# A change to a kernel

A Trainium2 kernel in raw Bass. Each change is traced through the code before it is run; then its result is given, and at the end why.

## The kernel

This version passes the check below. Parts that the changes do not touch are left out, as marked.

~~~python
from contextlib import ExitStack
import numpy as np
import concourse.bass as bass
from concourse import mybir
F32 = mybir.dt.float32
F32R = mybir.dt.float32r
BF16 = mybir.dt.bfloat16
I32 = mybir.dt.int32
U32 = mybir.dt.uint32
ALU = mybir.AluOpType
ACT = mybir.ActivationFunctionType
AX = mybir.AxisListType
P = 128
HD = 16
QB = 4
ROW = 260
COL_TOKEN, COL_EXPERT, COL_MEAN, COL_RSTD = 256, 257, 258, 259
NOWHERE = 1 << 30
EPS = 1e-5
RING = 20
GP = 2
W1R = 10
W1C = 192
LAG = 6
DEEP = 4
AT_ONCE = 8
FIRST_PAGES = 40
SCALE = HD ** -0.5
HI_LO = ((0, 0), (0, 1), (1, 0))
ROUND = 1.5 * 2.0 ** 30
C_IDENT, C_TRI, C_MASK, C_SEL, C_DOWN, C_TOKEN, C_ONE = 0, 128, 256, 258, 262, 294, 298
C_ALL = 299
def constants():
    c = np.zeros((P, C_ALL), np.float32)
    p = np.arange(P)
    c[:, C_IDENT:C_IDENT + P] = np.eye(P)
    c[:, C_TRI:C_TRI + P] = p[:, None] < p[None, :]
    c[:, C_MASK:C_MASK + 2] = p[:, None] // HD % 2 == np.arange(2)
    c[:, C_SEL:C_SEL + 4] = -1.0 * (p[:, None] % 32 == np.arange(4))
    c[:, C_DOWN:C_DOWN + 32] = 32 - np.arange(32)
    c[:, C_TOKEN:C_TOKEN + QB] = p[:, None] + P * np.arange(QB)
    c[64, C_ONE] = 1.0
    return c
def build(nc, x, ctxT, wq, wk, wv, wo, bq, bk, bv, bo, wr, rb, w1, w2, consts, out):
    NB = x.shape[0]
    D = x.shape[2]
    NQ = NB // QB
    E = wr.shape[2]
    HID = w2.shape[0] - 1
    TOKENS = NB * P
    PAGES = -(-(TOKENS // P + E) // RING) * RING
    x_q = x.rearrange("(q b) t d -> q t b d", b=QB)
    out_rows = out.rearrange("b t d -> (b t) d")
    pages = nc.dram_tensor("pages", (PAGES * P, ROW), F32).ap()
    page_view = pages.rearrange("(n p) c -> p n c", p=P)
    ctx = ExitStack()
    with ctx:
        def sb(name, shape, dt=F32):
            return ctx.enter_context(nc.sbuf_tensor(name, [P] + shape, dt))
        def ps(name):
            return ctx.enter_context(nc.psum_tensor(name, [P, 512], F32))
        def sem(name):
            return ctx.enter_context(nc.semaphore(name))
# ... lines 64 to 75 left out
        xs = sb("xs", [4, QB, D])
        row = sb("row", [4, QB, ROW])
        xn, xn2 = sb("xn", [QB, D]), sb("xn2", [QB, D])
        xnT = sb("xnT", [2, 2, QB * P], F32R)
# ... lines 80 to 83 left out
        qM = qk[:, 0:4096].rearrange("p (a m c t) -> p a m c t", a=2, m=2, c=2)
        kT = qk[:, 4096:6144].rearrange("p (a c t) -> p a c t", a=2, c=2)
        qMh = qM.bitcast(BF16).rearrange("p a m c (t w) -> p a m c t w", w=2)[:, :, :, :, :, 1]
        kTh = kT.bitcast(BF16).rearrange("p a c (t w) -> p a c t w", w=2)[:, :, :, :, 1]
        arena = sb("arena", [8192])
        pt = arena[:, 0:4096].rearrange("p (a g i k) -> p a g i k", a=2, g=4, i=4)
        vs = arena[:, 4096:8192].rearrange("p (a u h d) -> p a u h d", a=2, u=QB, h=16)
        wraw = arena[:, 0:6 * D].rearrange("p (w i d) -> p w i d", w=3, i=2)
        mx, mxT = sb("mx", [P], BF16), sb("mxT", [P], BF16)
        tr, inv, nrm, aT = sb("tr", [512]), sb("inv", [16]), sb("nrm", [2 * P]), sb("aT", [2, P])
        st1, ag1, rs1, nm1 = sb("st1", [QB, 6]), sb("ag1", [2, QB, 2]), sb("rs1", [2, QB]), sb("nm1", [2, QB])
        sq2 = sb("sq2", [2])
        lgs, lg = sb("lgs", [P]), sb("lg", [QB, E])
        top, eq, idx = sb("top", [QB]), sb("eq", [QB, E]), sb("idx", [QB])
        hot = sb("hot", [QB, E], BF16)
        rks, fits, slots_old = sb("rks", [(QB + 1) * E]), sb("fits", [QB, E]), sb("slots_old", [QB, E])
        rank, total = rks[:, 0:QB * E].rearrange("p (u e) -> p u e", u=QB), rks[:, QB * E:(QB + 1) * E]
        room, nxt, fresh, need, zer = (sb(n, [E]) for n in ("room", "nxt", "fresh", "need", "zer"))
        run = sb("run", [2, E])
        ends, step_d, grew, shift_d = (sb(n, [E]) for n in ("ends", "step_d", "grew", "shift_d"))
        t1 = sb("t1", [QB, E])
        slot, slot_i = sb("slot", [QB]), sb("slot_i", [QB], U32)
        tok, expert = sb("tok", [QB]), sb("expert", [QB])
        empty = sb("empty", [ROW])
        w2s = sb("w2s", [E, D])
        w1s = qk[:, 0:E * (2 * HID + 1)].rearrange("p (e h) -> p e h", e=E)
        pr = arena[:, 0:RING * ROW].rearrange("p (n c) -> p n c", c=ROW)
        at_pn = RING * ROW
        pn = arena[:, at_pn:at_pn + DEEP * D].rearrange("p (n c) -> p n c", c=D)
        at_pT = at_pn + DEEP * D
        pnT = arena[:, at_pT:at_pT + DEEP * 2 * P].rearrange("p (n t) -> p n t", n=DEEP)
        at_hT = at_pT + DEEP * 2 * P
        hT = arena[:, at_hT:at_hT + DEEP * P].rearrange("p (n t) -> p n t", n=DEEP)
        at_tab = at_hT + DEEP * P
        table = arena[0:1, at_tab:at_tab + PAGES].bitcast(I32)
        w1p = xs[:, :, :, :].rearrange("p q u d -> p (q u d)")[:, 0:W1R * W1C].rearrange("p (n c) -> p n c", c=W1C)
        own_expert = "the program writes 0 or an expert's number, 0 to E - 1, into every row of every page"
        sc = [ps(f"sc{g}") for g in range(4)]
        mb = [ps("m0"), ps("m1")]
        pA, pB = ps("pA"), ps("pB")
        m1h = mb[1][:, :].bitcast(BF16)
        names = """ld_c0 ld_c1 ld_cst ld_wk ld_wq ld_wv ld_b ld_wo ld_wr ld_w1 ld_w2 fill fill0 fill1 fill2 fill3
          pool_init dve_init cst_ready mask_ready wk_hi wq_hi wv_hi wk_lo wq_lo wv_lo w2_zero ex_init
          bvT_done bvT_out bo_done bo_out rbT_done rbp_out rb4_out
          S_done T_done PV_done O_done V_done proj_done mxT_done xnT_done xn2T_done lg_done lgT_done rk_done
          exp_out V_out proj_out xnT_out xn2T_out lgs_out rk_out xn_out xn2_out
          max_out mxT_out tr_out inv_out nrm_out aT_out x2_out sq_out stat1_out agg1_out xnTl_out
          lg_out top_out eq_out pick_out idx_out hot_out scan_out slot_out
          var1_out pow1_out mr1_out rstd1_out mean2_out sq2_out eps2_out var2_out pow2_out rstd2_out
          ctx_hi ctx_out xb_out tok_out expert_out meta_out
          need_out big_out fresh_out ends_out over_out fits_out old_out
          noff_out step_out fresh_slots all_slots grew_out shift_out nxt_old room_out nxt_out own_slots slot_int
          scattered table_in
          w1_out pn_out pT_done h_done y_done pT_out h_out po_out""".split()
        names += [f"ld_x{k}_{u}" for k in range(4) for u in range(QB)]
        names += [f"page_in{g}" for g in range(RING // GP)] + [f"wrote{g}" for g in range(RING // GP)]
        S = {n: sem(n) for n in names}
        def after(eng, name, per, q, k):
            eng.wait_ge(S[name], q * per + k + 1)
        block = ctx.enter_context(nc.Block())
        def live(q):
            return 0 <= q < NQ
        def back(s, u, n):
            d, v = divmod(u - n, QB)
            return s + d, v
        def proj_bank(q, n):
            return (pA, pB, mb[0], mb[1])[n] if q == 0 else pA
        def xnT_bank(q, h):
            return sc[2 + h] if q == 0 else pA
        def chunk_of(s, u):
            return (s + 2, 0) if u == 3 else (s + 1, u + 1)
        @block.sync
        def _(sp):
            def load_x(q, u):
                sp.dma_start(xs[:, q % 4, u], x[q * QB + u]).then_inc(S[f"ld_x{q % 4}_{u}"], 16)
            def load_ctx(q, c):
                if q >= 1:
                    after(sp, "ctx_out", 1, q - 1, 0)
                sp.dma_start(cT[:, c], ctxT[q, :, c]).then_inc(S[f"ld_c{c}"], 16)
            load_ctx(0, 0)
            load_ctx(0, 1)
            sp.dma_start(wraw[:, 1], wk).then_inc(S["ld_wk"], 16)
            for u in range(QB):
                load_x(0, u)
            sp.dma_start(cst[:, :], consts).then_inc(S["ld_cst"], 16)
            sp.dma_start(wraw[:, 2], wv).then_inc(S["ld_wv"], 16)
            sp.dma_start(wraw[:, 0], wq).then_inc(S["ld_wq"], 16)
            for dst, src in ((bq_s[:, :], bq), (bk_s[:, :], bk), (bv_s[:, :], bv), (bo_s[:, :], bo), (rb_s[:, :], rb)):
                sp.dma_start(dst, src).then_inc(S["ld_b"], 16)
            sp.dma_start(wo_s[:, :, :], wo).then_inc(S["ld_wo"], 16)
            for u in range(QB):
                load_x(1, u)
            sp.dma_start(wr_s[:, :, :], wr).then_inc(S["ld_wr"], 16)
            load_ctx(1, 0)
            load_ctx(1, 1)
# ... lines 179 to 182 left out
            for u in range(QB):
                load_x(3, u)
            sp.wait_ge(S["pool_init"], 6)
            sp.dma_start(page_view[:, 0:FIRST_PAGES, :],
                         empty[:, :].unsqueeze(1).to_broadcast([P, FIRST_PAGES, ROW])).then_inc(S["fill"], 16)
            load_ctx(3, 0)
            load_ctx(3, 1)
            for q in range(NQ):
                for u in range(QB):
                    after(sp, "x2_out", 4, q, u)
                    if u == 3 and q >= 2:
                        after(sp, "scattered", 64, q - 2, 63)
                    if live(q + 4):
                        load_x(q + 4, u)
                    n = FIRST_PAGES + 4 * q + u
                    if n < PAGES:
                        sp.dma_start(page_view[:, n, :], empty[:, :]).then_inc(S[f"fill{q % 4}"], 16)
                    if u == 3 and live(q + 4):
                        load_ctx(q + 4, 0)
                    if u == 0 and q >= 1 and live(q + 3):
                        load_ctx(q + 3, 1)
                if q == 1:
                    sp.dma_start(w2s[64:P, :, :], empty[64:P, 0:D].unsqueeze(1).to_broadcast([64, E, D])).then_inc(S["w2_zero"], 16)
                if q == 5:
                    sp.wait_ge(S["w2_zero"], 16)
                    sp.dma_start(w2s[0:HID + 1, :, :], w2).then_inc(S["ld_w2"], 16)
            after(sp, "T_done", 16, NQ - 1, 15)
            sp.dma_start(w1s, w1).then_inc(S["ld_w1"], 16)
            sp.wait_ge(S["scattered"], 64 * NQ)
            with nc.allow_non_contiguous_dma(reason="one word of each page"):
                sp.dma_start(table, pages.rearrange("(n p) c -> n p c", p=P)[:, 0, COL_EXPERT:COL_EXPERT + 1]
                             .rearrange("n c -> c n").bitcast(I32)).then_inc(S["table_in"], 16)
            for n in range(0, PAGES, GP):
                g = n % RING // GP
                if n >= RING:
                    sp.wait_ge(S[f"wrote{g}"], n // RING * (16 * GP))
                for k in range(GP):
                    sp.dma_start(pr[:, g * GP + k, :], page_view[:, n + k, :]).then_inc(S[f"page_in{g}"], 16)
            for g in range(RING // GP):
                sp.wait_ge(S[f"wrote{g}"], 16 * GP * (PAGES // RING))
        @block.gpsimd
        def _(pool):
            pool.memset(half[:, :], -0.5).then_inc(S["pool_init"], 1)
            pool.memset(mx[:, :], 0.0).then_inc(S["pool_init"], 1)
            for a in range(2):
                ins = pool.memset(vs[:, a, :, :, HD:2 * HD], 1.0)
            ins.then_inc(S["pool_init"], 1)
            pool.memset(empty[:, :], 0.0).then_inc(S["pool_init"], 1)
            pool.memset(room[:, :], 0.0)
            pool.memset(nxt[:, :], 0.0).then_inc(S["pool_init"], 1)
            pool.wait_ge(S["pool_init"], 5)
            pool.memset(empty[:, COL_TOKEN:COL_TOKEN + 1].bitcast(I32), NOWHERE).then_inc(S["pool_init"], 1)
            pool.wait_ge(S["pool_init"], 6)
            last_slot, last_token = pool.to_reg(PAGES * P - 1), pool.to_reg(TOKENS - 1)
            def rstd1(q):
                r, m, g = rs1[:, q % 2, :], nm1[:, q % 2, :], ag1[:, q % 2]
                after(pool, "agg1_out", 4, q, 3)
                if q >= 2:
                    after(pool, "xn_out", 2, q - 2, 1)
                pool.tensor_scalar(r, g[:, :, 1], EPS, None, ALU.add).then_inc(S["var1_out"], 1)
                after(pool, "var1_out", 1, q, 0)
                pool.tensor_tensor(r, r, half[:, :], ALU.pow).then_inc(S["pow1_out"], 1)
                after(pool, "pow1_out", 1, q, 0)
                pool.tensor_tensor(m, g[:, :, 0], r, ALU.mult).then_inc(S["mr1_out"], 1)
                after(pool, "mr1_out", 1, q, 0)
                pool.tensor_scalar(m, m, -1.0, None, ALU.mult).then_inc(S["rstd1_out"], 1)
            def rstd2(q, h):
                r, m = row[:, q % 4, 2 * h:2 * h + 2, COL_RSTD], row[:, q % 4, 2 * h:2 * h + 2, COL_MEAN]
                after(pool, "sq_out", 4, q, 2 * h + 1)
                pool.tensor_scalar(m, m, -1.0 / D, None, ALU.mult).then_inc(S["mean2_out"], 1)
                pool.tensor_scalar(r, r, EPS, None, ALU.add).then_inc(S["eps2_out"], 1)
                after(pool, "mean2_out", 2, q, h)
                pool.tensor_tensor(sq2[:, :], m, m, ALU.mult).then_inc(S["sq2_out"], 1)
                after(pool, "sq2_out", 2, q, h)
                after(pool, "eps2_out", 2, q, h)
                pool.tensor_tensor(r, r, sq2[:, :], ALU.subtract).then_inc(S["var2_out"], 1)
                after(pool, "var2_out", 2, q, h)
                pool.tensor_tensor(r, r, half[:, 0:2], ALU.pow).then_inc(S["pow2_out"], 1)
                after(pool, "pow2_out", 2, q, h)
                pool.tensor_tensor(m, m, r, ALU.mult).then_inc(S["rstd2_out"], 1)
            def add_bo(q):
                if q == 0:
                    pool.wait_ge(S["bo_out"], 1)
                after(pool, "xn_out", 2, q, 1)
                pool.tensor_tensor(xs[:, q % 4], xs[:, q % 4], bo_s[:, :].unsqueeze(1).to_broadcast([P, QB, D]),
                                   ALU.add).then_inc(S["xb_out"], 1)
            def split(q):
                for c in range(2):
                    pool.wait_ge(S[f"ld_c{c}"], q * 16 + 16)
                if q >= 2:
                    after(pool, "V_done", 4, q - 2, 3)
                pool.tensor_copy(cHi[:, q % 2], cT[:, :, :]).then_inc(S["ctx_hi"], 1)
                after(pool, "ctx_hi", 1, q, 0)
                pool.tensor_tensor(cLo[:, q % 2], cT[:, :, :], cHi[:, q % 2].bitcast(F32), ALU.subtract).then_inc(S["ctx_out"], 1)
            def meta(q):
                if q == 0:
                    pool.wait_ge(S["ld_cst"], 16)
                    pool.tensor_copy(tok[:, :], cst[:, C_TOKEN:C_TOKEN + QB]).then_inc(S["tok_out"], 1)
                after(pool, "idx_out", 1, q, 0)
                pool.tensor_scalar(expert[:, :], idx[:, :], -1.0, float(E), ALU.mult, ALU.add).then_inc(S["expert_out"], 1)
                after(pool, "tok_out", 1, q, 0)
                pool.tensor_copy(row[:, q % 4, :, COL_TOKEN].bitcast(I32), tok[:, :])
                after(pool, "expert_out", 1, q, 0)
                pool.tensor_copy(row[:, q % 4, :, COL_EXPERT].bitcast(I32), expert[:, :]).then_inc(S["meta_out"], 1)
                pool.tensor_scalar(tok[:, :], tok[:, :], float(QB * P), None, ALU.add).then_inc(S["tok_out"], 1)
            def each(t):
                return t[:, :].unsqueeze(1).to_broadcast([P, QB, E])
            def fresh_pages(q):
                after(pool, "rk_out", 1, q, 0)
                pool.tensor_tensor(need[:, :], total, room[:, :], ALU.subtract).then_inc(S["need_out"], 1)
                after(pool, "need_out", 1, q, 0)
                pool.tensor_scalar(fresh[:, :], need[:, :], (P - 1.0) / 2, ROUND, ALU.add, ALU.add).then_inc(S["big_out"], 1)
                after(pool, "big_out", 1, q, 0)
                pool.tensor_scalar(fresh[:, :], fresh[:, :], ROUND, None, ALU.subtract).then_inc(S["fresh_out"], 1)
                pool.tensor_tensor(fits[:, :, :], rank, each(room), ALU.subtract).then_inc(S["over_out"], 1)
                after(pool, "fresh_out", 1, q, 0)
                pool.tensor_tensor(ends[:, :], fresh[:, :], room[:, :], ALU.add).then_inc(S["ends_out"], 1)
                after(pool, "over_out", 1, q, 0)
                pool.tensor_scalar(fits[:, :, :], fits[:, :, :], 0.0, None, ALU.is_ge).then_inc(S["fits_out"], 1)
                pool.tensor_tensor(slots_old[:, :, :], rank, each(nxt), ALU.add).then_inc(S["old_out"], 1)
            def place(q):
                after(pool, "scan_out", 1, q, 0)
                after(pool, "ends_out", 1, q, 0)
                pool.tensor_tensor(step_d[:, :], run[:, q % 2, :], ends[:, :], ALU.subtract).then_inc(S["noff_out"], 1)
                pool.tensor_scalar(grew[:, :], fresh[:, :], 1.0, None, ALU.min).then_inc(S["grew_out"], 1)
                after(pool, "noff_out", 1, q, 0)
                pool.tensor_tensor(step_d[:, :], step_d[:, :], nxt[:, :], ALU.subtract).then_inc(S["step_out"], 1)
                pool.tensor_tensor(room[:, :], ends[:, :], total, ALU.subtract).then_inc(S["room_out"], 1)
                after(pool, "step_out", 1, q, 0)
                after(pool, "fits_out", 1, q, 0)
                pool.tensor_tensor(t1[:, :, :], fits[:, :, :], each(step_d), ALU.mult).then_inc(S["fresh_slots"], 1)
                pool.tensor_tensor(nxt[:, :], nxt[:, :], total, ALU.add).then_inc(S["nxt_old"], 1)
                after(pool, "fresh_slots", 1, q, 0)
                after(pool, "old_out", 1, q, 0)
                pool.tensor_tensor(t1[:, :, :], t1[:, :, :], slots_old[:, :, :], ALU.add).then_inc(S["all_slots"], 1)
                after(pool, "grew_out", 1, q, 0)
                pool.tensor_tensor(shift_d[:, :], grew[:, :], step_d[:, :], ALU.mult).then_inc(S["shift_out"], 1)
                after(pool, "all_slots", 1, q, 0)
                pool.tensor_tensor(t1[:, :, :], t1[:, :, :], hot[:, :, :], ALU.mult).then_inc(S["own_slots"], 1)
                after(pool, "shift_out", 1, q, 0)
                after(pool, "nxt_old", 1, q, 0)
                pool.tensor_tensor(nxt[:, :], nxt[:, :], shift_d[:, :], ALU.add).then_inc(S["nxt_out"], 1)
            def slots_as_integers(q):
                if q >= 1:
                    pool.wait_ge(S["scattered"], q * 64)
                after(pool, "slot_out", 1, q, 0)
                pool.tensor_copy(slot_i[:, :], slot[:, :]).then_inc(S["slot_int"], 1)
            def scatter(q):
                if q == 0:
                    pool.wait_ge(S["fill"], 16)
                if FIRST_PAGES + 4 * q < PAGES:
                    pool.wait_ge(S[f"fill{q % 4}"], q // 4 * 64 + 64)
                after(pool, "slot_int", 1, q, 0)
                after(pool, "meta_out", 1, q, 0)
                for u in range(QB):
                    pool.indirect_dma_start(
                        pages, bass.IndirectOffsetOnAxis(slot_i[:, u:u + 1], 0), row[:, q % 4, u, :], None,
                        bounds_check=last_slot, oob_is_err=False).then_inc(S["scattered"], 16)
            split(0)
            rstd1(0)
            split(1)
            for s in range(-1, NQ + 3):
                if live(s - 1):
                    rstd2(s - 1, 0)
                if live(s - 3):
                    place(s - 3)
                if live(s + 2):
                    rstd1(s + 2)
                if s >= 0 and live(s + 2):
                    split(s + 2)
                if live(s - 3):
                    slots_as_integers(s - 3)
                if live(s + 1):
                    add_bo(s + 1)
                if live(s - 3):
                    if live(s - 1):
                        after(pool, "sq_out", 4, s - 1, 3)
                    scatter(s - 3)
                if live(s - 1):
                    rstd2(s - 1, 1)
                if live(s - 2):
                    meta(s - 2)
                    fresh_pages(s - 2)
            for n in range(PAGES):
                r = n % RING
                after(pool, "po_out", 1, n, 0)
                pool.indirect_dma_start(
                    out_rows, bass.IndirectOffsetOnAxis(pr[:, r, COL_TOKEN:COL_TOKEN + 1].bitcast(U32), 0),
                    pr[:, r, 0:D], None, bounds_check=last_token, oob_is_err=False).then_inc(S[f"wrote{r // GP}"], 16)
        @block.scalar
        def _(act):
            act.wait_ge(S["ld_wk"], 16)
            act.activation(wqkv[:, 1, 0], wraw[:, 1], ACT.Copy).then_inc(S["wk_hi"], 1)
            act.wait_ge(S["ld_wv"], 16)
            act.activation(wqkv[:, 2, 0], wraw[:, 2], ACT.Copy).then_inc(S["wv_hi"], 1)
            act.wait_ge(S["ld_wq"], 16)
            act.activation(wqkv[:, 0, 0], wraw[:, 0], ACT.Copy, scale=SCALE).then_inc(S["wq_hi"], 1)
            def norm1(q, u):
                after(act, "rstd1_out", 1, q, 0)
                ins = act.activation(xn[:, u, :], xs[:, q % 4, u, :], ACT.Identity,
                                     scale=rs1[:, q % 2, u:u + 1], bias=nm1[:, q % 2, u:u + 1])
                if u % 2:
                    ins.then_inc(S["xn_out"], 1)
            def norm2(q, u):
                after(act, "rstd2_out", 2, q, u // 2)
                if u == 0:
                    after(act, "sq_out", 4, q, 2)
                ins = act.activation(xn2[:, u, :], row[:, q % 4, u, 0:D], ACT.Identity,
                                     scale=row[:, q % 4, u, COL_RSTD:COL_RSTD + 1],
                                     bias=row[:, q % 4, u, COL_MEAN:COL_MEAN + 1])
                if u % 2:
                    ins.then_inc(S["xn2_out"], 1)
            def squares(q, u):
                after(act, "x2_out", 4, q, u)
                act.activation(xn2[:, 2 * (u // 3), :], row[:, q % 4, u, 0:D], ACT.Square, scale=D ** -0.5,
                               accum_out=row[:, q % 4, u, COL_RSTD:COL_RSTD + 1]).then_inc(S["sq_out"], 1)
            def xnT_copy(q, h):
                after(act, "xnT_done", 2, q, h)
                act.activation(xnT[:, 0, :, 2 * P * h:2 * P * (h + 1)], xnT_bank(q, h)[:, :].rearrange("p (c t) -> p c t", c=2),
                               ACT.Copy).then_inc(S["xnT_out"], 1)
            def xn2T_copy(q, h):
                after(act, "xn2T_done", 2, q, h)
                act.activation(xn2T[:, :, 2 * P * h:2 * P * (h + 1)], pA[:, :].rearrange("p (c t) -> p c t", c=2),
                               ACT.Copy).then_inc(S["xn2T_out"], 1)
            def exps(q, u):
                for g in range(4):
                    after(act, "T_done", 16, q, 4 * u + g)
                    act.activation(pt[:, u % 2, g].rearrange("p i k -> p (i k)"), sc[g][:, :], ACT.Exp).then_inc(S["exp_out"], 1)
            def v_copy(q, u):
                after(act, "V_done", 4, q, u)
                act.activation(vs[:, q % 2, u, :, 0:HD], sc[0][:, 0:D].rearrange("p (h d) -> p h d", d=HD),
                               ACT.Copy).then_inc(S["V_out"], 1)
            def proj_copy(q, n):
                after(act, "proj_done", 4, q, n)
                c = n % 2
                if n < 2:
                    ins = act.activation(kT[:, q % 2, c], proj_bank(q, n)[:, :], ACT.Identity, bias=bk_s[:, c:c + 1])
                else:
                    for m in range(2):
                        ins = act.activation(qM[:, q % 2, m, c], proj_bank(q, n)[:, :], ACT.Identity,
                                             scale=cst[:, C_MASK + m:C_MASK + m + 1], bias=bqm[:, m, c:c + 1])
                ins.then_inc(S["proj_out"], 1)
            def logits_copy(q):
                after(act, "lg_done", 1, q, 0)
                act.activation(lgs[:, :], sc[1][:, 0:P], ACT.Identity, bias=rbp[:, 0:1]).then_inc(S["lgs_out"], 1)
            def logits_across(q):
                after(act, "lgT_done", 1, q, 0)
                if q >= 1:
                    after(act, "eq_out", 1, q - 1, 0)
                act.activation(lg[:, :, :].rearrange("p u e -> p (u e)"), sc[1][:, 0:P], ACT.Copy).then_inc(S["lg_out"], 1)
            def rank_copy(q):
                after(act, "rk_done", 1, q, 0)
                if q >= 1:
                    after(act, "own_slots", 1, q - 1, 0)
                act.activation(rks[:, :], sc[1][:, 0:(QB + 1) * E], ACT.Copy).then_inc(S["rk_out"], 1)
            act.wait_ge(S["ld_b"], 80)
            for s in range(-2, NQ + 2):
                for u in range(QB):
                    if u < 2 and live(s + 1):
# ... lines 442 to 483 left out
            def pnT_copy(n):
                after(act, "pT_done", 1, n, 0)
                act.activation(pnT[:, n % DEEP, :], sc[n % 2][:, 0:256], ACT.Copy).then_inc(S["pT_out"], 1)
            def h_copy(n):
                after(act, "h_done", 1, n, 0)
                act.activation(hT[0:HID, n % DEEP, :], sc[2 + n % 2][0:HID, 0:P], ACT.Relu,
                               bias=w1p[0:HID, n % W1R, 2 * HID:2 * HID + 1]).then_inc(S["h_out"], 1)
# ... lines 491 to 496 left out
        def _(dve):
            dve.memset(run[:, :, :], 0.0).then_inc(S["dve_init"], 1)
            dve.memset(zer[:, :], 0.0).then_inc(S["dve_init"], 1)
            dve.memset(ones_b[:, :], 1.0).then_inc(S["dve_init"], 1)
            dve.wait_ge(S["dve_init"], 3)
            def own(name, value, ins):
                ins.then_inc(S[name], 1)
                dve.wait_ge(S[name], value)
            def stats1(q, batches):
                if batches[0] == 0 and q >= 2:
                    after(dve, "rstd1_out", 1, q - 2, 0)
                if q >= 1:
                    after(dve, "agg1_out", 4, q - 1, batches[-1])
                for u in batches:
                    dve.wait_ge(S[f"ld_x{q % 4}_{u}"], q // 4 * 16 + 16)
                    dve.bn_stats(st1[:, u, :], xs[:, q % 4, u, :]).then_inc(S["stat1_out"], 1)
                for u in batches:
                    after(dve, "stat1_out", 4, q, u)
                    dve.bn_aggr(ag1[:, q % 2, u, :], st1[:, u, :]).then_inc(S["agg1_out"], 1)
            def maxima(q, u, half_):
                after(dve, "S_done", 8, q, 2 * u + half_)
                for i in range(2):
                    g = 2 * half_ + i
                    ins = dve.tensor_reduce(mx[:, 32 * g:32 * g + 4], mb[i][:, :].rearrange("p (h k) -> p h k", h=4), AX.X, ALU.max)
                ins.then_inc(S["max_out"], 1)
            def residual(q, u):
                after(dve, "O_done", 4, q, u)
                if u == 0:
                    after(dve, "xb_out", 1, q, 0)
                    if q >= 4:
                        after(dve, "scattered", 64, q - 4, 63)
                dve.scalar_tensor_tensor(row[:, q % 4, u, 0:D], pB[:, 0:D], 1.0, xs[:, q % 4, u, :], ALU.mult, ALU.add,
                                         accum_out=row[:, q % 4, u, COL_MEAN:COL_MEAN + 1]).then_inc(S["x2_out"], 1)
            def mxT_copy(q, u):
                after(dve, "mxT_done", 4, q, u)
                dve.tensor_copy(mxT[:, :], m1h[:, 0:P]).then_inc(S["mxT_out"], 1)
            def xnT_lo(q, h):
                after(dve, "xnT_out", 2, q, h)
                hi, lo = (xnT[:, n, :, 2 * P * h:2 * P * (h + 1)] for n in range(2))
                dve.tensor_tensor(lo, xnT_bank(q, h)[:, :].rearrange("p (c t) -> p c t", c=2), hi.bitcast(F32),
                                  ALU.subtract).then_inc(S["xnTl_out"], 1)
            def normalise(q, u):
                after(dve, "PV_done", 4, q, u)
                dve.transpose(tr[:, :], pB[:, :]).then_inc(S["tr_out"], 1)
                after(dve, "tr_out", 4, q, u)
                dve.reciprocal(inv[:, :], tr[:, :].rearrange("p (k r) -> p k r", r=32)[:, :, HD]).then_inc(S["inv_out"], 1)
                after(dve, "inv_out", 4, q, u)
                dve.tensor_tensor(nrm[:, :].rearrange("p (k m d) -> p m k d", m=2, d=HD),
                                  tr[:, :].rearrange("p (m k r) -> p m k r", m=2, r=32)[:, :, :, 0:HD],
                                  inv[:, :].rearrange("p (m k) -> p m k", m=2).unsqueeze(3).to_broadcast([P, 2, 8, HD]),
                                  ALU.mult).then_inc(S["nrm_out"], 1)
                after(dve, "nrm_out", 4, q, u)
                dve.transpose(aT[:, :, :].rearrange("p c t -> p (c t)"), nrm[:, :]).then_inc(S["aT_out"], 1)
            def over_e(t):
                return t[:, :].unsqueeze(2).to_broadcast([P, QB, E])
            def best(q):
                after(dve, "lg_out", 1, q, 0)
                own("top_out", q + 1, dve.tensor_reduce(top[:, :], lg[:, :, :], AX.X, ALU.max))
                dve.tensor_tensor(eq[:, :, :], lg[:, :, :], over_e(top), ALU.is_equal).then_inc(S["eq_out"], 1)
            def choose(q):
                down = cst[:, C_DOWN:C_DOWN + E].unsqueeze(1).to_broadcast([P, QB, E])
                after(dve, "eq_out", 1, q, 0)
                own("pick_out", q + 1, dve.tensor_tensor(eq[:, :, :], eq[:, :, :], down, ALU.mult))
                if q >= 1:
                    after(dve, "expert_out", 1, q - 1, 0)
                own("idx_out", q + 1, dve.tensor_reduce(idx[:, :], eq[:, :, :], AX.X, ALU.max))
                if q >= 1:
                    after(dve, "own_slots", 1, q - 1, 0)
                dve.tensor_tensor(hot[:, :, :], down, over_e(idx), ALU.is_equal).then_inc(S["hot_out"], 1)
            def scan(q):
                after(dve, "fresh_out", 1, q, 0)
                dve.tensor_tensor_scan(run[:, q % 2, :], fresh[:, :], zer[:, :], run[:, 1 - q % 2, E - 1:E],
                                       ALU.add, ALU.add).then_inc(S["scan_out"], 1)
            def slot_sum(q):
                after(dve, "own_slots", 1, q, 0)
                if q >= 1:
                    after(dve, "slot_int", 1, q - 1, 0)
                dve.tensor_reduce(slot[:, :], t1[:, :, :], AX.X, ALU.add).then_inc(S["slot_out"], 1)
            def low(w):
                dve.wait_ge(S[("wq_hi", "wk_hi", "wv_hi")[w]], 1)
                dve.scalar_tensor_tensor(wqkv[:, w, 1], wraw[:, w], SCALE if w == 0 else 1.0, wqkv[:, w, 0].bitcast(F32),
                                         ALU.mult, ALU.subtract).then_inc(S[("wq_lo", "wk_lo", "wv_lo")[w]], 1)
            def query_masks():
                dve.wait_ge(S["ld_b"], 16 * 5)
                for m in range(2):
                    ins = dve.tensor_scalar(bqm[:, m, :], bq_s[:, :], cst[:, C_MASK + m:C_MASK + m + 1], SCALE, ALU.mult, ALU.mult)
                ins.then_inc(S["mask_ready"], 1)
                dve.tensor_copy(rb4[:, :, :], rb_s[:, :].unsqueeze(1).to_broadcast([P, QB, E])).then_inc(S["rb4_out"], 1)
            def biases():
                dve.wait_ge(S["bvT_done"], 1)
                dve.tensor_copy(bvT[:, :, :].rearrange("p c t -> p (c t)"), pB[:, 0:2 * P]).then_inc(S["bvT_out"], 1)
                dve.wait_ge(S["rbT_done"], 1)
                dve.tensor_copy(rbp[:, :], sc[3][:, 0:1]).then_inc(S["rbp_out"], 1)
            def output_bias():
                dve.wait_ge(S["bo_done"], 1)
                dve.tensor_tensor(bo_s[:, :], bo_s[:, :], pB[:, 0:D], ALU.add).then_inc(S["bo_out"], 1)
            stats1(0, (0, 1, 2, 3))
            dve.wait_ge(S["ld_cst"], 16)
            dve.tensor_copy(ident_b[:, :], cst[:, C_IDENT:C_IDENT + P])
            dve.tensor_copy(tri_b[:, :], cst[:, C_TRI:C_TRI + P])
            dve.tensor_copy(sel_b[:, :, :], cst[:, C_SEL:C_SEL + 4].unsqueeze(2).to_broadcast([P, 4, P])).then_inc(S["cst_ready"], 1)
            low(1)
            low(2)
            low(0)
            query_masks()
            for s in range(-2, NQ + 3):
                for u in range(QB):
# ... lines 604 to 606 left out
                    if live(s):
                        maxima(s, u, 1)
                    if live(q2):
                        residual(q2, u2)
                    if live(s):
                        mxT_copy(s, u)
                    if u < 2 and live(s + 1):
                        xnT_lo(s + 1, u)
                    if u == 2 and live(s - 2):
                        choose(s - 2)
                    if s == 0 and u == 0:
                        output_bias()
                    if live(q1):
                        normalise(q1, u1)
                    if live(qn):
                        maxima(qn, un, 0)
                    if s == -1 and u == 3:
                        biases()
                    if u == 0:
                        if live(s + 3):
                            stats1(s + 3, (0,))
                        if live(s - 3):
                            slot_sum(s - 3)
                    if u == 1 and live(s - 2):
                        best(s - 2)
                    if u == 2 and live(s + 3):
                        stats1(s + 3, (1, 2))
                    if u == 3:
                        if live(s + 3):
                            stats1(s + 3, (3,))
                        if live(s - 2):
                            scan(s - 2)
            def page_norm(n, e):
                r = n % RING
                if n >= W1R:
                    after(dve, "h_out", 1, n - W1R, 0)
                dve.tensor_copy(w1p[:, n % W1R, 0:2 * HID + 1], w1s[:, bass.ds(e, 1), :].rearrange("p e h -> p (e h)")).then_inc(S["w1_out"], 1)
                if r % GP == 0:
                    dve.wait_ge(S[f"page_in{r // GP}"], (n // RING + 1) * (16 * GP))
                if n >= DEEP:
                    after(dve, "pT_done", 1, n - DEEP, 0)
                dve.tensor_scalar(pn[:, n % DEEP, :], pr[:, r, 0:D], pr[:, r, COL_RSTD:COL_RSTD + 1],
                                  pr[:, r, COL_MEAN:COL_MEAN + 1], ALU.mult, ALU.add).then_inc(S["pn_out"], 1)
            def page_out(n):
                r = n % RING
                after(dve, "y_done", 1, n, 0)
                dve.scalar_tensor_tensor(pr[:, r, 0:D], mid[n % 4][:, 0:D], 0.0, pr[:, r, 0:D], ALU.max, ALU.add).then_inc(S["po_out"], 1)
            mid = [mb[0], mb[1], pA, pB]
            dve.memset(w1p[:, :, 2 * HID + 1:W1C], 0.0)
            dve.tensor_copy(hT[64:P, :, :].rearrange("p n t -> p (n t)"),
                            cst[64:P, C_ONE:C_ONE + 1].to_broadcast([64, DEEP * P])).then_inc(S["ex_init"], 1)
            dve.wait_ge(S["ld_w1"], 16)
            dve.wait_ge(S["table_in"], 16)
            for n in range(PAGES + LAG):
                if n < PAGES:
# ... lines 662 to 667 left out
        def _(pe):
            ident = cst[:, C_IDENT:C_IDENT + P]
            def transposes(q, h, src, name):
                bank = xnT_bank(q, h) if name == "xnT_done" else pA
                for c in range(2):
                    for v in range(2):
                        ins = pe.transpose(bank[:, (2 * c + v) * P:(2 * c + v + 1) * P], src[:, 2 * h + v, c * P:(c + 1) * P], ident)
                ins.then_inc(S[name], 1)
            def project(q, n):
                c = n % 2
                w = 1 if n < 2 else 0
                for i in range(2):
                    for a, b in HI_LO:
                        src = (cHi, cLo)[b][:, q % 2] if n < 2 else xnT[:, b]
                        ins = pe.matmul(proj_bank(q, n)[:, :], wqkv[:, w, a, i, c * P:(c + 1) * P], src[:, i, :],
                                        start=(i == 0 and (a, b) == HI_LO[0]), stop=(i == 1 and (a, b) == HI_LO[-1]))
                ins.then_inc(S["proj_done"], 1)
            def values(q, u):
                for i in range(2):
                    for a, b in HI_LO:
                        ins = pe.matmul(sc[0][:, 0:D], (cHi, cLo)[a][:, q % 2, i, u * P:(u + 1) * P], wqkv[:, 2, b, i, :],
                                        start=(i == 0 and (a, b) == HI_LO[0]), stop=(i == 1 and (a, b) == HI_LO[-1]))
                ins.then_inc(S["V_done"], 1)
            def scores_for_max(q, u, half_):
                for j in range(4):
                    for i in range(2):
                        g, m, c = 2 * half_ + i, j // 2, j % 2
                        rows = slice(32 * g, 32 * g + 32)
                        ins = pe.matmul(mb[i][:, j * P:(j + 1) * P], qMh[rows, q % 2, m, c, u * P:(u + 1) * P],
                                        kTh[rows, q % 2, c, u * P:(u + 1) * P], start=True, stop=True)
                ins.then_inc(S["S_done"], 1)
            def max_transpose(q, u):
                after(pe, "max_out", 8, q, 2 * u + 1)
                pe.transpose(m1h[:, 0:P], mx[:, :], ident_b[:, :]).then_inc(S["mxT_done"], 1)
            def scores(q, u):
                for c in range(2):
                    for g in range(4):
                        rows = slice(32 * g, 32 * g + 32)
                        dst = sc[g][:, :].rearrange("p (m c t) -> p c m t", m=2, c=2)[:, c]
                        pe.matmul(dst, kT[rows, q % 2, c, u * P:(u + 1) * P], qM[rows, q % 2, :, c, u * P:(u + 1) * P],
                                  start=(c == 0), stop=False, skip_group_check=True)
            def subtract_max(q, u):
                after(pe, "mxT_out", 4, q, u)
                for pair in ((0, 1), (2, 3)):
                    for j in range(4):
                        for g in pair:
                            rows = slice(32 * g, 32 * g + 32)
                            ins = pe.matmul(sc[g][:, j * P:(j + 1) * P], sel_b[rows, j, :], mxT[rows, :],
                                            start=False, stop=True, skip_group_check=True)
                            if j == 3:
                                ins.then_inc(S["T_done"], 1)
            def attend(q, u):
                for j in range(4):
                    for g in range(4):
                        h = 8 * (j % 2) + 2 * g + j // 2
                        ins = pe.matmul(pB[32 * g:32 * g + 32, j * P:(j + 1) * P], vs[:, q % 2, u, h, :], pt[:, u % 2, g, j, :],
                                        start=True, stop=True)
                ins.then_inc(S["PV_done"], 1)
            def project_out(q, u):
                after(pe, "aT_out", 4, q, u)
                for i in range(2):
                    ins = pe.matmul(pB[:, 0:D], aT[:, i, :], wo_s[:, i, :], start=(i == 0), stop=(i == 1))
                ins.then_inc(S["O_done"], 1)
            def logits(q):
                for i in range(2):
                    for u in range(QB):
                        ins = pe.matmul(sc[1][32 * u:32 * u + 32, 0:P], wr_s[:, i, :], xn2T[:, i, u * P:(u + 1) * P],
                                        start=(i == 0), stop=(i == 1))
                ins.then_inc(S["lg_done"], 1)
            def logits_transpose(q):
                after(pe, "lgs_out", 1, q, 0)
                pe.transpose(sc[1][:, 0:P], lgs[:, :], ident).then_inc(S["lgT_done"], 1)
            def ranks(q):
                after(pe, "hot_out", 1, q, 0)
                for v in range(QB - 1):
                    pe.matmul(sc[1][:, (v + 1) * E:QB * E], ones_b[:, :], hot[:, v:v + 1].to_broadcast([P, QB - 1 - v, E]),
                              start=(v == 0), stop=False, skip_group_check=True)
                pe.matmul(sc[1][:, 0:QB * E], tri_b[:, :], hot[:, :, :], start=False, stop=True, skip_group_check=True)
                for v in range(QB):
                    ins = pe.matmul(sc[1][:, QB * E:(QB + 1) * E], ones_b[:, :], hot[:, v], start=False, stop=(v == QB - 1),
                                    skip_group_check=True)
                ins.then_inc(S["rk_done"], 1)
            def biases():
                pe.wait_ge(S["ld_b"], 80)
                for c in range(2):
                    ins = pe.transpose(pB[:, c * P:(c + 1) * P], bv_s[:, c * P:(c + 1) * P], ident)
                ins.then_inc(S["bvT_done"], 1)
                pe.wait_ge(S["rb4_out"], 1)
                pe.transpose(sc[3][:, 0:P], rb4[:, :, :].rearrange("p u e -> p (u e)"), ident).then_inc(S["rbT_done"], 1)
            def output_bias():
                pe.wait_ge(S["ld_wo"], 16)
                pe.wait_ge(S["bvT_out"], 1)
                for i in range(2):
                    ins = pe.matmul(pB[:, 0:D], bvT[:, i, :], wo_s[:, i, :], start=(i == 0), stop=(i == 1))
                ins.then_inc(S["bo_done"], 1)
# ... lines 763 to 765 left out
            pe.wait_ge(S["pool_init"], 3)
            for s in range(-2, NQ + 2):
                for u in range(QB):
                    q1, u1 = back(s, u, 1)
# ... lines 770 to 773 left out
                    if live(s):
                        if live(q1 + 1):
                            after(pe, "V_out", 4, q1 + 1, u1)
                        else:
                            after(pe, "exp_out", 16, q1, 4 * u1 + 3)
                        if u == 0 and live(s - 2):
# ... lines 780 to 858 left out
            def page_transpose(n):
                if n >= 2:
                    after(pe, "pT_out", 1, n - 2, 0)
                after(pe, "pn_out", 1, n, 0)
                for c in range(2):
                    ins = pe.transpose(sc[n % 2][:, c * P:(c + 1) * P], pn[:, n % DEEP, c * P:(c + 1) * P], ident)
                ins.then_inc(S["pT_done"], 1)
            def page_first(n):
                after(pe, "w1_out", 1, n, 0)
                after(pe, "pT_out", 1, n, 0)
                if n >= 2:
                    after(pe, "h_out", 1, n - 2, 0)
                for i in range(2):
                    ins = pe.matmul(sc[2 + n % 2][:, 0:P], w1p[:, n % W1R, i * HID:i * HID + P],
                                    pnT[:, n % DEEP, i * P:(i + 1) * P], start=(i == 0), stop=(i == 1))
                ins.then_inc(S["h_done"], 1)
            def page_second(n, e):
                if n >= 4:
                    after(pe, "po_out", 1, n - 4, 0)
                after(pe, "h_out", 1, n, 0)
                pe.matmul(mid[n % 4][:, 0:D], hT[:, n % DEEP, :], w2s[:, bass.ds(e, 1), :].rearrange("p e d -> p (e d)"),
                          start=True, stop=True).then_inc(S["y_done"], 1)
            mid = [mb[0], mb[1], pA, pB]
            pe.wait_ge(S["ex_init"], 1)
            pe.wait_ge(S["ld_w2"], 16)
            pe.wait_ge(S["table_in"], 16)
            for n in range(PAGES + 4):
                if n < PAGES:
# ... lines 887 to 893 left out
def kernel(**inputs):
# ... lines 895 to 899 left out
    def columns(w):
        return w.T.reshape(d // P, P, -1).transpose(1, 0, 2)
    def per_feature(v):
        return v.reshape(d // P, P).T
    def on_all(v):
        return np.broadcast_to(v, (P,) + v.shape)
# ... lines 906 to 922 left out
    args = [nc.dram_tensor(k, v.shape, mybir.dt.from_np(v.dtype), kind="ExternalInput").ap() for k, v in arrays.items()]
    args.append(nc.dram_tensor("out", x.shape, F32, kind="ExternalOutput").ap())
# ... lines 925 to 928 left out
~~~

## The check

Each version is built for the chip and then run in the instruction-level simulator with its race detector on. The run must end, and the outputs must be finite and agree with the reference within bounds. A version can fail by a data race, a semaphore race, a deadlock, NaN or inf, wrong values, a read of memory that it has not written, or a refusal by the build. The simulator fills memory that was never written with NaN and refuses most reads of bytes that still belong to an earlier tile.

## Change 1, to the kernel above

~~~diff
--- before.py
+++ after.py
@@ -102,7 +102,7 @@
         run = sb("run", [2, E])
         ends, step_d, grew, shift_d = (sb(n, [E]) for n in ("ends", "step_d", "grew", "shift_d"))
         t1 = sb("t1", [QB, E])
-        slot, slot_i = sb("slot", [QB]), sb("slot_i", [QB], U32)
+        slot, slot_i = sb("slot", [QB]), sb("slot_i", [2, QB], U32)
         tok, expert = sb("tok", [QB]), sb("expert", [QB])
         empty = sb("empty", [ROW])
         w2s = sb("w2s", [E, D])
@@ -323,10 +323,10 @@
                 after(pool, "nxt_old", 1, q, 0)
                 pool.tensor_tensor(nxt[:, :], nxt[:, :], shift_d[:, :], ALU.add).then_inc(S["nxt_out"], 1)
             def slots_as_integers(q):
-                if q >= 1:
-                    pool.wait_ge(S["scattered"], q * 64)
+                if q >= 2:
+                    pool.wait_ge(S["scattered"], (q - 1) * 64)
                 after(pool, "slot_out", 1, q, 0)
-                pool.tensor_copy(slot_i[:, :], slot[:, :]).then_inc(S["slot_int"], 1)
+                pool.tensor_copy(slot_i[:, q % 2, :], slot[:, :]).then_inc(S["slot_int"], 1)
             def scatter(q):
                 if q == 0:
                     pool.wait_ge(S["fill"], 16)
@@ -336,7 +336,7 @@
                 after(pool, "meta_out", 1, q, 0)
                 for u in range(QB):
                     pool.indirect_dma_start(
-                        pages, bass.IndirectOffsetOnAxis(slot_i[:, u:u + 1], 0), row[:, q % 4, u, :], None,
+                        pages, bass.IndirectOffsetOnAxis(slot_i[:, q % 2, u:u + 1], 0), row[:, q % 4, u, :], None,
                         bounds_check=last_slot, oob_is_err=False).then_inc(S["scattered"], 16)
             split(0)
             rstd1(0)
@@ -344,7 +344,7 @@
             for s in range(-1, NQ + 3):
                 if live(s - 1):
                     rstd2(s - 1, 0)
-                if live(s - 3):
+                if live(s - 3) and s - 3 < NQ - 2:
                     place(s - 3)
                 if live(s + 2):
                     rstd1(s + 2)
@@ -355,14 +355,17 @@
                 if live(s + 1):
                     add_bo(s + 1)
                 if live(s - 3):
-                    if live(s - 1):
+                    if s == NQ:
+                        rstd2(s - 1, 1)
+                    elif live(s - 1):
                         after(pool, "sq_out", 4, s - 1, 3)
                     scatter(s - 3)
-                if live(s - 1):
+                if live(s - 1) and s < NQ:
                     rstd2(s - 1, 1)
                 if live(s - 2):
                     meta(s - 2)
-                    fresh_pages(s - 2)
+                    if s - 2 < NQ - 2:
+                        fresh_pages(s - 2)
             for n in range(PAGES):
                 r = n % RING
                 after(pool, "po_out", 1, n, 0)
@@ -567,6 +570,46 @@
                 after(dve, "fresh_out", 1, q, 0)
                 dve.tensor_tensor_scan(run[:, q % 2, :], fresh[:, :], zer[:, :], run[:, 1 - q % 2, E - 1:E],
                                        ALU.add, ALU.add).then_inc(S["scan_out"], 1)
+            def each(t):
+                return t[:, :].unsqueeze(1).to_broadcast([P, QB, E])
+            def last_places(q):
+                after(dve, "rk_out", 1, q, 0)
+                after(dve, "room_out", 1, q - 1, 0)
+                after(dve, "nxt_out", 1, q - 1, 0)
+                dve.tensor_tensor(need[:, :], total, room[:, :], ALU.subtract).then_inc(S["need_out"], 1)
+                dve.tensor_tensor(fits[:, :, :], rank, each(room), ALU.subtract).then_inc(S["over_out"], 1)
+                after(dve, "need_out", 1, q, 0)
+                dve.tensor_scalar(fresh[:, :], need[:, :], (P - 1.0) / 2, ROUND, ALU.add, ALU.add).then_inc(S["big_out"], 1)
+                dve.tensor_tensor(slots_old[:, :, :], rank, each(nxt), ALU.add).then_inc(S["old_out"], 1)
+                after(dve, "big_out", 1, q, 0)
+                dve.tensor_scalar(fresh[:, :], fresh[:, :], ROUND, None, ALU.subtract).then_inc(S["fresh_out"], 1)
+                after(dve, "over_out", 1, q, 0)
+                dve.tensor_scalar(fits[:, :, :], fits[:, :, :], 0.0, None, ALU.is_ge).then_inc(S["fits_out"], 1)
+                scan(q)
+                dve.tensor_tensor(ends[:, :], fresh[:, :], room[:, :], ALU.add).then_inc(S["ends_out"], 1)
+                after(dve, "scan_out", 1, q, 0)
+                after(dve, "ends_out", 1, q, 0)
+                dve.tensor_tensor(step_d[:, :], run[:, q % 2, :], ends[:, :], ALU.subtract).then_inc(S["noff_out"], 1)
+                after(dve, "noff_out", 1, q, 0)
+                dve.tensor_tensor(step_d[:, :], step_d[:, :], nxt[:, :], ALU.subtract).then_inc(S["step_out"], 1)
+                dve.tensor_scalar(grew[:, :], fresh[:, :], 1.0, None, ALU.min).then_inc(S["grew_out"], 1)
+                after(dve, "step_out", 1, q, 0)
+                after(dve, "fits_out", 1, q, 0)
+                dve.tensor_tensor(t1[:, :, :], fits[:, :, :], each(step_d), ALU.mult).then_inc(S["fresh_slots"], 1)
+                after(dve, "fresh_slots", 1, q, 0)
+                after(dve, "old_out", 1, q, 0)
+                dve.tensor_tensor(t1[:, :, :], t1[:, :, :], slots_old[:, :, :], ALU.add).then_inc(S["all_slots"], 1)
+                after(dve, "all_slots", 1, q, 0)
+                dve.tensor_tensor(t1[:, :, :], t1[:, :, :], hot[:, :, :], ALU.mult).then_inc(S["own_slots"], 1)
+                slot_sum(q)
+                if q < NQ - 1:
+                    dve.tensor_tensor(room[:, :], ends[:, :], total, ALU.subtract).then_inc(S["room_out"], 1)
+                    dve.tensor_tensor(nxt[:, :], nxt[:, :], total, ALU.add).then_inc(S["nxt_old"], 1)
+                    after(dve, "grew_out", 1, q, 0)
+                    dve.tensor_tensor(shift_d[:, :], grew[:, :], step_d[:, :], ALU.mult).then_inc(S["shift_out"], 1)
+                    after(dve, "shift_out", 1, q, 0)
+                    after(dve, "nxt_old", 1, q, 0)
+                    dve.tensor_tensor(nxt[:, :], nxt[:, :], shift_d[:, :], ALU.add).then_inc(S["nxt_out"], 1)
             def slot_sum(q):
                 after(dve, "own_slots", 1, q, 0)
                 if q >= 1:
@@ -625,7 +668,7 @@
                     if u == 0:
                         if live(s + 3):
                             stats1(s + 3, (0,))
-                        if live(s - 3):
+                        if live(s - 3) and s - 3 < NQ - 2:
                             slot_sum(s - 3)
                     if u == 1 and live(s - 2):
                         best(s - 2)
@@ -634,8 +677,10 @@
                     if u == 3:
                         if live(s + 3):
                             stats1(s + 3, (3,))
-                        if live(s - 2):
+                        if live(s - 2) and s - 2 < NQ - 2:
                             scan(s - 2)
+                        elif live(s - 2):
+                            last_places(s - 2)
             def page_norm(n, e):
                 r = n % RING
                 if n >= W1R:
~~~

### Trace

1. Hunks in order.
- `slot_i` grows from `[QB]` to `[2, QB]` U32, 16 more bytes per partition.
- `slots_as_integers` waits `(q - 1) * 64` on `scattered` from q = 2, instead of `q * 64` from q = 1. It writes `slot_i[:, q % 2, :]`.
- `scatter` reads its offsets from `slot_i[:, q % 2, u:u + 1]`.
- The pool loop skips `place` for q = NQ-2 and NQ-1.
- At s = NQ, `rstd2(NQ-1, 1)` moves ahead of `scatter(NQ-3)`. `fresh_pages` is skipped for the last two q.
- The vector engine gains `each` and `last_places`, touching `need, fresh, fits, ends, slots_old, step_d, grew, t1, room, nxt, shift_d` and their semaphores.
- The loop's `slot_sum` is skipped for the last two q, and `last_places` replaces `scan` there.

2. Are the new vector operands legal? All are F32 SBUF tensors, broadcasts, or bf16 `hot`, which the pool read the same way. No PSUM tensor is named. `need + 63.5 + ROUND` works in fp32, where the spacing near 1.5·2^30 is 128, so it rounds to whole pages as before. `slot_i[:, q % 2, u:u+1]` is still `[P, 1]`. `slot_sum` is defined after `last_places` but before the call, so the name resolves.

3. Who hands `room`, `nxt`, `step_d` and `t1` from pool to vector? The pool runs `place(NQ-3)` at s = NQ. The vector engine runs `last_places(NQ-2)` at s = NQ, u = 3, after waiting `rk_out`, `room_out(NQ-3)` and `nxt_out(NQ-3)`. The pool's `nxt_out` instruction follows waits on `shift_out` and `nxt_old`, so `step_d` and `grew` have been read. `own_slots(NQ-3)` was awaited by `choose(NQ-2)` at u = 2, which covers `t1`, `fits` and `slots_old`. The increments of `need_out` and the others by two engines are therefore ordered: the pool's counts up to NQ-2 precede the vector's NQ-1.

4. Is each same-engine read-after-write waited for? `need_out` before `fresh`, `big_out` before the subtract, `over_out` before `is_ge`. `scan` waits `fresh_out`, which also precedes `ends`. `scan_out` and `ends_out` precede `step_d`. `noff_out`, `step_out`, `fits_out`, `fresh_slots`, `old_out`, `all_slots` and `own_slots` follow in turn, and `grew_out` precedes `shift_d`. For q = NQ-1 the waits on `room_out` and `nxt_out` name the vector's own increments from NQ-2. Nothing is missing.

5. Can `rank_copy(NQ-1)` overwrite `rks` too early? It waits `own_slots(NQ-2)`, and the vector still reads `total` for `room` and `nxt` after that. It also waits `rk_done(NQ-1)`. That needs `hot_out(NQ-1)` from `choose(NQ-1)`, which the vector issues after waiting `nxt_old` and `nxt_out`. `room` precedes them in its strict FIFO. Closed by `after(pe, "hot_out", 1, q, 0)`.

6. Is there a cycle in the tail? Pool s = NQ: `slots_as_integers(NQ-3)` needs the vector's `slot_sum(NQ-3)` at s = NQ, u = 0. Then `rstd2(NQ-1, 1)` needs `sq_out(NQ-1, 3)`, the same wait that stood there before. `meta(NQ-2)` needs `choose`. On the vector, `slot_sum(NQ-2)` needs `slot_int(NQ-3)`, already issued by the pool. At s = NQ+1 the pool converts NQ-2, and the vector's `choose(NQ-1)` needs `expert_out(NQ-2)`, issued at pool s = NQ. `slot_sum(NQ-1)` needs `slot_int(NQ-2)`. All go forward, so no cycle.

7. Does the weaker wait on `scattered` still name particular scatters? Each `scatter(q)` makes four DMAs, 64 counts in all. Before, `slots_as_integers(q)` waited `q * 64`, everything issued so far, so no two batches were ever in flight together. Now at q = 2 it waits 64 with 128 counts issued. The wait is meant to show that scatter 0 has finished reading `slot_i[:, 0]`. Can scatter 1's increments meet it? The Trainium skill's DMA page says engines finish independently, and that two DMAs in flight on one semaphore can fill each other's count. Being on the same queue does not order their increments.

8. Is scatter 1 held behind scatter 0 by some other chain? Pool s = 4 runs `rstd1(6)` before `scatter(1)` if NQ > 6. It needs `agg1_out(6, 3)`, hence `load_x(6, 3)`, which the sync engine issues at its q = 2, u = 3 after `after(sp, "scattered", 64, q - 2, 63)`, i.e. 64. Scatter 1 had not been issued then, so that 64 is all scatter 0. In general `scatter(q)` follows `rstd1(q + 5)`, which implies `scattered >= q * 64`. This fences the batches in the steady state, so step 7's q = 2 example closes for NQ > 6.

9. Does that fence last to the end? It requires `live(s + 2)`, i.e. q + 5 < NQ. For q = NQ-5, pool s = NQ-2, `rstd1(NQ)` and `split(NQ)` do not run. What remains before `scatter(NQ-5)`:
- `add_bo(NQ-1)` needs `xn_out(NQ-1)` and so `load_x(NQ-1, 3)`, issued at sync q = NQ-5 after scatter NQ-7.
- `sq_out(NQ-3, 3)` comes through `residual(NQ-3, 0)`, which waits for scatter NQ-7.
- `fill` for q = NQ-5, where present, is issued after the sync wait for scatter NQ-7.
- The new own wait is `(NQ-6) * 64`, which is also through NQ-7.

None requires scatter NQ-6 to have ended. The removed `q * 64` wait was what did.

10. Next trip, pool s = NQ-1, `slots_as_integers(NQ-4)`: it waits `(NQ-5) * 64`. Issued by now: batches 0 to NQ-5, `(NQ-4) * 64` counts. Outstanding batches may be NQ-6 and NQ-5 together. With NQ = 8 for illustration: wait 192, batches 2 and 3 both possibly in flight, 256 issued. For example 48 counts of batch 2 and 16 of batch 3 reach 192 while a DMA of batch 2 still may read `slot_i[:, 0]`, which the copy for q = 4 then overwrites. Other waits at the same value, such as `residual(NQ-2, 0)`, which guards `row`, and sync at q = NQ-4, are equally ambiguous, so they do not rescue it. The later tail trips are looser still. The lines left out contain scalar and tensor work; the printed helpers of those engines carry no wait on `scattered`.

11. Would the values be wrong on the usual schedule? Scatters are a whole loop trip apart, so the older batch normally has landed long before. The outputs would then be right, and the fault is one of ordering that a detector sees.

12. Weighing: the handover to the vector engine closes at every point. The remaining fault is that `scattered` is shared by two batches in flight in the tail, while `pool.wait_ge(S["scattered"], (q - 1) * 64)` can be met by either batch's increments. The page loads and page writes use one semaphore per group, `page_in{g}` and `wrote{g}`, so such a wait there never spans two batches. The forecast is a semaphore race. The doubt is whether the detector counts increments from one pool queue as ordered.

Verdict before the run: it fails with a semaphore race (chance of passing: 36 in 100).

### Result

The version failed with a semaphore race.

~~~text
SemaphoreRace: Pool (I-3534) increments semaphore 209:scattered from 1728 to 1744 and is not ordered after SP (I-580)'s wait for it >= 1728, which can be met by Pool (I-3457) (incremented it to 1680), Pool (I-3458) (incremented it to 1696), Pool (I-3459) (incremented it to 1712), Pool (I-3460) (incremented it to 1728) and also by Pool (I-3458) (incremented it to 1696), Pool (I-3459) (incremented it to 1712), Pool (I-3460) (incremented it to 1728) and this update: on hardware the wait may pass after either.
~~~

## Trying a fix

Steps 9 and 10 found this: SP's `wait >= 1728` is (26 + 1) * 64, for batch 26 at sync q = 28. Pool I-3457 to I-3460 are that batch's DMAs, and I-3534 (1728 to 1744) is the first of batch 27. `scatter(q)` must again follow count `q * 64`.

~~~diff
--- before.py
+++ after.py
@@ -329,4 +329,6 @@
                 pool.tensor_copy(slot_i[:, q % 2, :], slot[:, :]).then_inc(S["slot_int"], 1)
             def scatter(q):
+                if q >= 1:
+                    pool.wait_ge(S["scattered"], q * 64)
                 if q == 0:
                     pool.wait_ge(S["fill"], 16)
~~~

Every increment of batch q now follows the increments of all earlier batches, so the waits in SP, `residual` and `slots_as_integers` each name one batch. The early copy into the other half of `slot_i` stays. No count, tensor or semaphore is added, and the wait needs only DMAs already issued, so no cycle arises. The remaining risk is a fault in the handover to `last_places`, which the first message may have hidden; its waits appear complete. Chance of passing: 86 in 100.

The patched version passed the check.

The run confirms that the wait at the head of `scatter` closes the race and that the `last_places` handover passes; nothing was run on a chip. The patch cures the fault but gives up the overlap between scatter batches in the tail; before the tail, step 8's fence already allowed none. Converting into the other half of `slot_i` may still overlap. "must again follow" is too strong: a separate semaphore for one overlapping batch, the last, with the waits for that batch moved to it and the `q * 64` wait kept for the others, would also do. The wait in `slots_as_integers` is now implied by the one in `scatter(q - 1)`.

## Why change 1 failed

The deciding rule is in the message and in the Trainium skill's DMA page: DMAs in flight on one semaphore can fill each other's count. Before the change, the `q * 64` wait in `slots_as_integers(q)` protected every batch, the tail included.

A chip could be harmed (not run). `residual(NQ-2, 0)` waits at the same value before rewriting `row`, while the older batch may still be reading it.

The trace in hindsight. The forecast was right. Step 9 decided it, and step 10 named the sync wait at q = NQ-4 as ambiguous, which is the reported wait if NQ is 32 (inferred, as NQ is not printed).

Step 5 has one false phrase: the vector issues `choose(NQ-1)` "after waiting `nxt_old` and `nxt_out`". By then `last_places(NQ-2)` has waited `shift_out` and `nxt_old`. `nxt_out` is awaited in `last_places(NQ-1)`, after that `choose`. The conclusion holds through `nxt_old` alone, and the patched version's pass agrees with it.

Step 11's claim that the older batch has normally landed is a guess, not run. The first result settles step 12's doubt: increments from the one Pool queue are not taken as ordered.

To carry over. When a wait on a DMA semaphore shared by successive batches is loosened, recheck every other wait on that semaphore, and check in the loop's last trips whether the indirect fences that separate the batches still run.
